# Prologue reordering, PE warm-up matmuls and rescheduled per-batch engine streams in a hand-synchronised gated attention and FFN block

A Trainium2 kernel in raw Bass, reviewed for correctness before it was run.

## The reference

~~~python
import numpy as np
import jax
import jax.numpy as jnp
def _softmax(x, axis=-1):
    return jax.nn.softmax(x, axis=axis)
def _gelu(x):
    return jax.nn.gelu(x, approximate=True)
def _silu(x):
    return jax.nn.silu(x)
def _sigmoid(x):
    return jax.nn.sigmoid(x)
def _layernorm(x, axis=-1, eps=1e-05):
    m = jnp.mean(x, axis=axis, keepdims=True)
    v = jnp.var(x, axis=axis, keepdims=True)
    return (x - m) / jnp.sqrt(v + eps)
def _scatter_add(tgt, idx, src, axis=0):
    return tgt.at[idx].add(src)
def _segment_sum(src, seg, n):
    return jax.ops.segment_sum(src, seg, n)
kernel_name = 'mk_flamingo_gated_d1_seqx_r4_50b054'
def setup_inputs(seed: int=0):
    np.random.seed(seed)
    _w = jnp.asarray
    def _rec_inputs():
        import jax
        import jax.numpy as jnp
        _rk = jax.random.key(seed)
        x = 7.22e-05 + 1 * jax.random.normal(jax.random.fold_in(_rk, 1), (4, 512, 512), jnp.float32)
        _lenS = 512 - jax.random.randint(jax.random.fold_in(_rk, 7), (4,), 0, max(1, 512 // 4) + 1, jnp.int32)
        _lenS2 = 512 - jax.random.randint(jax.random.fold_in(_rk, 8), (4,), 0, max(1, 512 // 4) + 1, jnp.int32)
        _ctx_1024P = jax.random.normal(jax.random.fold_in(_rk, 11), (4, 16, 256), jnp.float32)
        _ctx_1024c = jax.random.dirichlet(jax.random.fold_in(_rk, 511), 0.3 * jnp.ones((16,), jnp.float32), (4, 512))
        _ctx_1024t = jnp.einsum('bsk,bkd->bsd', _ctx_1024c, _ctx_1024P)
        _ctx_1024t = _ctx_1024t * jax.lax.rsqrt(jnp.mean(jnp.square(_ctx_1024t)) + 1e-12) * 0.953939
        ctx_1024 = 2.81802e-05 + 1.00001 * (_ctx_1024t + 0.3 * jax.random.normal(jax.random.fold_in(_rk, 611), (4, 512, 256), jnp.float32))
        _g = jax.random.normal(jax.random.fold_in(_rk, 9001), (2, 1), jnp.float32)
        _g = jnp.sign(_g) * jnp.maximum(jnp.abs(_g), 1.0) + (_g == 0) * 1.0
        g_xattn = _g[0]
        g_ffn = _g[1]
        return (x, ctx_1024, g_xattn, g_ffn)
    x, ctx_1024, g_xattn, g_ffn = _rec_inputs()
    def _L0_xattn_setup():
        import jax, jax.numpy as jnp
        import numpy as np
        key = jax.random.key(seed)
        ks = jax.random.split(key, 6)
        B, L, N, C, D = (8, 128, 512, 256, 128)
        return {'teacher_logits': jax.random.normal(ks[0], (B, L, N), dtype=jnp.float32), 'teacher_features': jax.random.normal(ks[1], (B, N, C), dtype=jnp.float32), 'Wq': jax.random.normal(ks[2], (D, C), dtype=jnp.float32) * (1.0 / np.sqrt(C)), 'bq': jnp.zeros((D,), dtype=jnp.float32), 'Wk': jax.random.normal(ks[3], (D, C), dtype=jnp.float32) * (1.0 / np.sqrt(C)), 'bk': jnp.zeros((D,), dtype=jnp.float32)}
    _L0_xattn_all = _L0_xattn_setup()
    _L0_xattn_in = {k: v for k, v in _L0_xattn_all.items() if k in ('Wq', 'bq', 'Wk', 'bk')}
    del _L0_xattn_all
    def _L0_ffn_setup():
        import jax, jax.numpy as jnp
        import numpy as np
        EPS = 1e-07
        CURVATURE = 1.0
        MAX_NORM_RATIO = 0.99
        B, L, N, K = (4, 512, 512, 512)
        def _ternary_init(key, n, k):
            rand = jax.random.normal(key, (n, k), dtype=jnp.float32)
            threshold = 0.5 * jnp.mean(jnp.abs(rand))
            return jnp.where(rand > threshold, 1.0, jnp.where(rand < -threshold, -1.0, 0.0)).astype(jnp.float32)
        key = jax.random.key(seed)
        kx, kw = jax.random.split(key)
        x = jax.random.normal(kx, (B, L, N), dtype=jnp.float32)
        weight = _ternary_init(kw, N, K)
        scale = jnp.full((K,), 1.0 / np.sqrt(N), dtype=jnp.float32)
        return {'x': x, 'weight': weight, 'scale': scale}
    _L0_ffn_all = _L0_ffn_setup()
    _L0_ffn_in = {k: v for k, v in _L0_ffn_all.items() if k in ('weight', 'scale')}
    del _L0_ffn_all
    return {'x': x, 'ctx_1024': ctx_1024, 'g_xattn': g_xattn, 'g_ffn': g_ffn, 'L0_xattn_Wq': _L0_xattn_in['Wq'], 'L0_xattn_bq': _L0_xattn_in['bq'], 'L0_xattn_Wk': _L0_xattn_in['Wk'], 'L0_xattn_bk': _L0_xattn_in['bk'], 'L0_ffn_weight': _L0_ffn_in['weight'], 'L0_ffn_scale': _L0_ffn_in['scale']}
def reference(x, ctx_1024, g_xattn, g_ffn, L0_xattn_Wq, L0_xattn_bq, L0_xattn_Wk, L0_xattn_bk, L0_ffn_weight, L0_ffn_scale):
    import jax
    import jax.numpy as jnp
    def _L0_xattn_ref(teacher_logits, teacher_features, Wq, bq, Wk, bk):
        import jax, jax.numpy as jnp
        import numpy as np
        query = jnp.einsum('bnc,dc->bnd', teacher_features, Wq) + bq
        key = jnp.einsum('bnc,dc->bnd', teacher_features, Wk) + bk
        energy = jnp.einsum('bnd,bmd->bnm', query, key)
        attention = jax.nn.softmax(energy, axis=-1)
        x_m = jnp.einsum('bln,bmn->blm', teacher_logits, attention)
        return x_m
    def _L0_ffn_ref(x, weight, scale):
        import jax, jax.numpy as jnp
        import numpy as np
        EPS = 1e-07
        CURVATURE = 1.0
        MAX_NORM_RATIO = 0.99
        B, L, N, K = (4, 512, 512, 512)
        def _ternary_init(key, n, k):
            rand = jax.random.normal(key, (n, k), dtype=jnp.float32)
            threshold = 0.5 * jnp.mean(jnp.abs(rand))
            return jnp.where(rand > threshold, 1.0, jnp.where(rand < -threshold, -1.0, 0.0)).astype(jnp.float32)
        sqrt_c = jnp.sqrt(jnp.float32(CURVATURE))
        out = jnp.einsum('bln,nk->blk', x, weight) * scale
        v_norm = jnp.maximum(jnp.linalg.norm(out, axis=-1, keepdims=True), EPS)
        scaled_norm = sqrt_c * v_norm
        out = out * (jnp.tanh(scaled_norm) / (scaled_norm + EPS))
        max_norm = MAX_NORM_RATIO / sqrt_c
        o_norm = jnp.maximum(jnp.linalg.norm(out, axis=-1, keepdims=True), EPS)
        out = out * jnp.minimum(max_norm / o_norm, 1.0)
        return out.astype(x.dtype)
    x = x + jnp.tanh(g_xattn[0]) * _L0_xattn_ref(_layernorm(x, axis=-1), ctx_1024, L0_xattn_Wq, L0_xattn_bq, L0_xattn_Wk, L0_xattn_bk)
    x = x + jnp.tanh(g_ffn[0]) * _L0_ffn_ref(_layernorm(x, axis=-1), L0_ffn_weight, L0_ffn_scale)
    return x
_drawn_inputs = setup_inputs
def setup_inputs(seed=0):
    import zlib
    import numpy as np
    out = dict(_drawn_inputs(seed))
    spreads = {'L0_xattn_bq': (0.0, 0.1),
     'L0_xattn_bk': (0.0, 0.1),
     'L0_ffn_scale': (0.04419417306780815, 0.2)}
    factors = {}
    for name, (base, spread) in spreads.items():
        noise = np.random.default_rng([zlib.crc32(name.encode()), seed]).standard_normal(out[name].shape)
        drawn = base * np.exp(spread * noise) if base else spread * noise
        out[name] = jnp.asarray(drawn.astype(out[name].dtype))
    for name, factor in factors.items():
        out[name] = (out[name] * factor).astype(out[name].dtype)
    return out
~~~

## The kernel before

This version passed the check below.

~~~python
from contextlib import ExitStack
import concourse.bass as bass
from concourse import mybir
F32 = mybir.dt.float32
F32R = mybir.dt.float32r
ALU = mybir.AluOpType
ACT = mybir.ActivationFunctionType
AX_X = mybir.AxisListType.X
LN_EPS = 1e-5
NORM_EPS = 1e-7
MAX_NORM = 0.99
TURNS_PROLOGUE = ["W", "C0", "C1", "X0", "X1", "P0", "P1", "P2", "P3"]
TURNS_BODY = ["X2", "C0", "C1", "X3", "Z0", "X0", "Z1", "X1", "Z2", "Z3", "P0", "P1", "P2", "P3"]
TURNS_LAST = ["X2", "X3", "Z0", "Z1", "Z2", "Z3"]
def gated_block(nc, x, ctx, g_xattn, g_ffn, wq, bq, wk, bk, w, scale, out):
    P = 128
    B, S, N = x.shape
    C = ctx.shape[2]
    D = wq.shape[0]
    T = S // P
    CT = C // P
    assert (T, CT, D, N, S) == (4, 2, P, T * P, T * P)
    LAST = B - 1
    def turn(b, name):
        if b is None:
            k = TURNS_PROLOGUE.index(name)
            return k % 2, k + 1
        names = TURNS_LAST if isinstance(b, int) and b == LAST else TURNS_BODY
        k = names.index(name)
        return (len(TURNS_PROLOGUE) + k) % 2, len(TURNS_PROLOGUE) + len(TURNS_BODY) * b + k + 1
    with ExitStack() as stack:
        def sbuf(name, shape, dt=F32):
            return stack.enter_context(nc.sbuf_tensor(name, shape, dt))
        def psum(name):
            return stack.enter_context(nc.psum_tensor(name, [P, 512], F32))
        def sem(name):
            return stack.enter_context(nc.semaphore(name))
        x_rows = sbuf("x_rows", [P, T, N])
        ctx_rows = sbuf("ctx_rows", [P, T, C])
        wqk_rows = sbuf("wqk_rows", [P, 2 * C])
        w_rows = sbuf("w_rows", [P, T, N])
        scale_all = sbuf("scale_all", [P, N])
        b_q = sbuf("b_q", [P, 1])
        b_k = sbuf("b_k", [P, 1])
        gates = sbuf("gates", [P, 2])
        tanh_gates = sbuf("tanh_gates", [P, 2])
        ident = sbuf("ident", [P, P])
        half = sbuf("half", [P, T])
        minus_half = sbuf("minus_half", [P, T])
        wqk_hi, wqk_lo = (sbuf(f"wqk_{s}", [P, 2 * C], F32R) for s in ("hi", "lo"))
        ct_hi, ct_lo = (sbuf(f"ct_{s}", [P, CT, S], F32R) for s in ("hi", "lo"))
        qk_hi, qk_lo = (sbuf(f"qk_{s}", [P, 2, S], F32R) for s in ("hi", "lo"))
        pt_hi, pt_lo = (sbuf(f"pt_{s}", [P, T, S], F32R) for s in ("hi", "lo"))
        xt_hi, xt_lo = (sbuf(f"xt_{s}", [P, 2, N], F32R) for s in ("hi", "lo"))
        zt_hi, zt_lo = (sbuf(f"zt_{s}", [P, 2, N], F32R) for s in ("hi", "lo"))
        w_hi, w_lo = (sbuf(f"w_{s}", [P, T, N], F32R) for s in ("hi", "lo"))
        probs = sbuf("probs", [P, T, S])
        probs_n = sbuf("probs_n", [P, T, S])
        xn = sbuf("xn", [P, T, N])
        y_rows = sbuf("y_rows", [P, T, N])
        z_rows = sbuf("z_rows", [P, 2, N])
        t_rows = sbuf("t_rows", [P, T, N])
        squares = sbuf("squares", [P, N])
        neg_max, exp_sum, inv_sum = (sbuf(n, [P, T]) for n in ("neg_max", "exp_sum", "inv_sum"))
        x_bn, y_bn = (sbuf(n, [P, T, 6]) for n in ("x_bn", "y_bn"))
        x_mv, y_mv = (sbuf(n, [P, T, 2]) for n in ("x_mv", "y_mv"))
        x_ve, x_rstd, x_nm = (sbuf(n, [P, T]) for n in ("x_ve", "x_rstd", "x_nm"))
        y_ve, y_rstd, y_nm = (sbuf(n, [P, T]) for n in ("y_ve", "y_rstd", "y_nm"))
        sq_sum, norm, v_norm, v_eps, v_inv, v_tanh, f_exp, o_raw, o_norm, o_inv, clip, f_all = (
            sbuf(n, [P, T]) for n in ("sq_sum", "norm", "v_norm", "v_eps", "v_inv", "v_tanh", "f_exp",
                                      "o_raw", "o_norm", "o_inv", "clip", "f_all"))
        turn_ps = [psum(f"turn_ps{i}") for i in range(2)]
        front_ps = [psum(f"front_ps{i}") for i in range(2)]
        pv_ps = [psum(f"pv_ps{i}") for i in range(2)]
        ffn_ps = [psum(f"ffn_ps{i}") for i in range(2)]
        ctx_in, wqk_in, small_in, w_in, scale_in = (sem(n) for n in ("ctx_in", "wqk_in", "small_in", "w_in", "scale_in"))
        x_in = [sem(f"x_in{l}") for l in range(T)]
        stored = [sem(f"stored{l}") for l in range(T)]
        turned, hi_done, lo_done = sem("turned"), sem("hi_done"), sem("lo_done")
        consts_done, ident_done, gates_done = sem("consts_done"), sem("ident_done"), sem("gates_done")
        w_hi_done, w_lo_done = sem("w_hi_done"), sem("w_lo_done")
        qk_done, qk_hi_done, qk_lo_done = sem("qk_done"), sem("qk_hi_done"), sem("qk_lo_done")
        energy_done, max_done, exp_done, inv_done, probs_done = (
            sem(n) for n in ("energy_done", "max_done", "exp_done", "inv_done", "probs_done"))
        x_bn_done, x_mv_done, x_ve_done, x_rstd_done, x_nm_done, xn_done = (
            sem(n) for n in ("x_bn_done", "x_mv_done", "x_ve_done", "x_rstd_done", "x_nm_done", "xn_done"))
        pv_done, y_done, y_bn_done, y_mv_done, y_ve_done, y_rstd_done, y_nm_done, z_done = (
            sem(n) for n in ("pv_done", "y_done", "y_bn_done", "y_mv_done", "y_ve_done", "y_rstd_done", "y_nm_done",
                             "z_done"))
        ffn_done, t_done, sq_done, final_done = (sem(n) for n in ("ffn_done", "t_done", "sq_done", "final_done"))
        norm_done, v_norm_done, v_eps_done, v_inv_done, v_tanh_done, f_exp_done, o_raw_done, o_norm_done, o_inv_done, \
            clip_done, gated_done, f_done = (sem(n) for n in ("norm_done", "v_norm_done", "v_eps_done", "v_inv_done", "v_tanh_done",
                                                  "f_exp_done", "o_raw_done", "o_norm_done", "o_inv_done",
                                                  "clip_done", "gated_done", "f_done"))
        block = stack.enter_context(nc.Block())
        @block.sync
        def _(sp):
            def load_ctx(b):
                if not isinstance(b, int) or b > 0:
                    sp.wait_ge(turned, turn(b - 2, "C1")[1] if not isinstance(b, int) or b > 1 else turn(None, "C1")[1])
                sp.dma_start(ctx_rows[:, :, :], ctx[b].rearrange("(t p) c -> p t c", p=P)).then_inc(ctx_in, 16)
            def load_x(b, l):
                if not isinstance(b, int) or b > 0:
                    sp.wait_ge(y_done, T * (b - 1) + l + 1)
                sp.dma_start(x_rows[:, l, :], x[b, l * P:(l + 1) * P, :]).then_inc(x_in[l], 16)
            def store(b, l):
                sp.wait_ge(final_done, T * b + l + 1)
                sp.dma_start(out[b, l * P:(l + 1) * P, :], t_rows[:, l, :]).then_inc(stored[l], 16)
            def body(b, first=False, front=True):
                if front:
                    load_ctx(b + 1)
                for l in range(T):
                    if front:
                        load_x(b + 1, l)
                    if l == 1 and not first:
                        store(b - 1, 2)
                        store(b - 1, 3)
                store(b, 0)
                store(b, 1)
            load_ctx(0)
            for l in range(T):
                load_x(0, l)
            sp.dma_start(w_rows[:, :, :], w.rearrange("(t p) n -> p t n", p=P)).then_inc(w_in, 16)
            sp.dma_start(scale_all[:, :], scale.rearrange("(a n) -> a n", a=1).to_broadcast([P, N])).then_inc(scale_in, 16)
            body(0, first=True)
            with sp.Fori(1, LAST) as b:
                body(b)
            body(LAST, front=False)
            store(LAST, 2)
            store(LAST, 3)
            for l in range(T):
                sp.wait_ge(stored[l], 16 * B)
        @block.gpsimd
        def _(pool):
            def count(value):
                return value if isinstance(value, int) else pool.to_reg(value)
            def layer_norm_x(b, l):
                n = count(T * b + l + 1)
                pool.wait_ge(consts_done, 2)
                pool.wait_ge(x_mv_done, n)
                pool.tensor_scalar(x_ve[:, l:l + 1], x_mv[:, l, 1:2], LN_EPS, 0.0, ALU.add, ALU.add).then_inc(x_ve_done, 1)
                pool.tensor_scalar(x_nm[:, l:l + 1], x_mv[:, l, 0:1], -1.0, 0.0, ALU.mult, ALU.add).then_inc(x_nm_done, 1)
                pool.wait_ge(x_ve_done, n)
                pool.tensor_tensor(x_rstd[:, l:l + 1], x_ve[:, l:l + 1], minus_half[:, 0:1], ALU.pow).then_inc(x_rstd_done, 1)
                pool.wait_ge(consts_done, 2)
                pool.wait_ge(x_nm_done, n)
                pool.wait_ge(x_rstd_done, n)
                pool.tensor_scalar(xn[:, l, :], x_rows[:, l, :], x_nm[:, l:l + 1], x_rstd[:, l:l + 1],
                                   ALU.add, ALU.mult).then_inc(xn_done, 1)
            def layer_norm_y(b, l):
                n = count(T * b + l + 1)
                pool.wait_ge(consts_done, 2)
                pool.wait_ge(y_mv_done, n)
                pool.tensor_scalar(y_ve[:, l:l + 1], y_mv[:, l, 1:2], LN_EPS, 0.0, ALU.add, ALU.add).then_inc(y_ve_done, 1)
                pool.tensor_scalar(y_nm[:, l:l + 1], y_mv[:, l, 0:1], -1.0, 0.0, ALU.mult, ALU.add).then_inc(y_nm_done, 1)
                pool.wait_ge(y_ve_done, n)
                pool.tensor_tensor(y_rstd[:, l:l + 1], y_ve[:, l:l + 1], minus_half[:, 0:1], ALU.pow).then_inc(y_rstd_done, 1)
                pool.wait_ge(consts_done, 2)
                pool.wait_ge(y_nm_done, n)
                pool.wait_ge(y_rstd_done, n)
                pool.tensor_scalar(z_rows[:, l % 2, :], y_rows[:, l, :], y_nm[:, l:l + 1], y_rstd[:, l:l + 1],
                                   ALU.add, ALU.mult).then_inc(z_done, 1)
            def normalize(b, m):
                n = count(T * b + m + 1)
                pool.wait_ge(gates_done, 1)
                pool.wait_ge(inv_done, n)
                pool.tensor_scalar(probs_n[:, m, :], probs[:, m, :], inv_sum[:, m:m + 1], tanh_gates[:, 0:1],
                                   ALU.mult, ALU.mult).then_inc(probs_done, 1)
            def ffn_norm(b, h):
                c, n = slice(2 * h, 2 * h + 2), count(2 * b + h + 1)
                pool.wait_ge(sq_done, T * b + 2 * h + 2)
                pool.tensor_tensor(norm[:, c], sq_sum[:, c], half[:, c], ALU.pow).then_inc(norm_done, 1)
                pool.wait_ge(consts_done, 2)
                pool.wait_ge(norm_done, n)
                pool.tensor_scalar(v_norm[:, c], norm[:, c], NORM_EPS, 0.0, ALU.max, ALU.add).then_inc(v_norm_done, 1)
                pool.tensor_scalar(v_eps[:, c], norm[:, c], NORM_EPS, NORM_EPS, ALU.max, ALU.add).then_inc(v_eps_done, 1)
            def ffn_exp(b, h):
                c, n = slice(2 * h, 2 * h + 2), count(2 * b + h + 1)
                pool.wait_ge(v_inv_done, n)
                pool.wait_ge(v_tanh_done, n)
                pool.tensor_tensor(f_exp[:, c], v_tanh[:, c], v_inv[:, c], ALU.mult).then_inc(f_exp_done, 1)
                pool.wait_ge(f_exp_done, n)
                pool.tensor_tensor(o_raw[:, c], norm[:, c], f_exp[:, c], ALU.mult).then_inc(o_raw_done, 1)
                pool.wait_ge(consts_done, 2)
                pool.wait_ge(o_raw_done, n)
                pool.tensor_scalar(o_norm[:, c], o_raw[:, c], NORM_EPS, 0.0, ALU.max, ALU.add).then_inc(o_norm_done, 1)
            def ffn_factor(b, h):
                c, n = slice(2 * h, 2 * h + 2), count(2 * b + h + 1)
                pool.wait_ge(consts_done, 2)
                pool.wait_ge(o_inv_done, n)
                pool.tensor_scalar(clip[:, c], o_inv[:, c], MAX_NORM, 1.0, ALU.mult, ALU.min).then_inc(clip_done, 1)
                pool.wait_ge(consts_done, 2)
                pool.wait_ge(clip_done, n)
                pool.tensor_scalar(clip[:, c], clip[:, c], tanh_gates[:, 1:2], 1.0, ALU.mult, ALU.mult).then_inc(gated_done, 1)
                pool.wait_ge(gated_done, n)
                pool.tensor_tensor(f_all[:, c], clip[:, c], f_exp[:, c], ALU.mult).then_inc(f_done, 1)
            def body(b, first=False, front=True):
                if not first:
                    ffn_norm(b - 1, 1)
                    ffn_exp(b - 1, 1)
                layer_norm_y(b, 0)
                if not first:
                    ffn_factor(b - 1, 1)
                layer_norm_y(b, 1)
                if front:
                    layer_norm_x(b + 1, 0)
                    layer_norm_x(b + 1, 1)
                layer_norm_y(b, 2)
                if front:
                    layer_norm_x(b + 1, 2)
                    normalize(b + 1, 0)
                    normalize(b + 1, 1)
                layer_norm_y(b, 3)
                if front:
                    normalize(b + 1, 2)
                    normalize(b + 1, 3)
                    layer_norm_x(b + 1, 3)
                ffn_norm(b, 0)
                ffn_exp(b, 0)
                ffn_factor(b, 0)
            pool.memset(ident[:, :], 0.0).then_inc(ident_done, 1)
            pool.memset(half[:, :], 0.5).then_inc(consts_done, 1)
            pool.memset(minus_half[:, :], -0.5).then_inc(consts_done, 1)
            pool.wait_ge(ident_done, 1)
            pool.affine_select(out=ident[:, :], in_=ident[:, :], compare_op=ALU.not_equal, fill=1.0, base=0,
                               pattern=[[-1, P]], channel_multiplier=1).then_inc(ident_done, 1)
            layer_norm_x(0, 0)
            layer_norm_x(0, 1)
            for m in range(T):
                normalize(0, m)
            layer_norm_x(0, 2)
            layer_norm_x(0, 3)
            body(0, first=True)
            with pool.Fori(1, LAST) as b:
                body(b)
            body(LAST, front=False)
            ffn_norm(LAST, 1)
            ffn_exp(LAST, 1)
            ffn_factor(LAST, 1)
        @block.scalar
        def _(act):
            def hi(b, name, dst):
                bank, n = turn(b, name)
                act.wait_ge(turned, n)
                act.activation(dst, turn_ps[bank][:, :], ACT.Copy).then_inc(hi_done, 1)
            def hi_x(b, l):
                hi(b, f"X{l}", xt_hi[:, l % 2, :])
            def hi_z(b, l):
                hi(b, f"Z{l}", zt_hi[:, l % 2, :])
            def hi_p(b, j):
                hi(b, f"P{j}", pt_hi[:, j, :])
            def project_hi(b):
                for i, bias in ((0, b_q), (1, b_k)):
                    act.wait_ge(qk_done, 2 * b + i + 1)
                    act.activation(qk_hi[:, i, :], front_ps[i][:, :], ACT.Identity, bias=bias[:, 0:1]).then_inc(qk_hi_done, 1)
            def exp(b, m):
                act.wait_ge(max_done, T * b + m + 1)
                act.activation(probs[:, m, :], front_ps[m % 2][:, :], ACT.Exp, bias=neg_max[:, m:m + 1],
                               accum_out=exp_sum[:, m:m + 1]).then_inc(exp_done, 1)
            def square(b, l):
                act.wait_ge(t_done, T * b + l + 1)
                if not isinstance(b, int) or b > 0 or l > 0:
                    act.wait_ge(sq_done, T * b + l)
                act.activation(squares[:, :], t_rows[:, l, :], ACT.Square, accum_out=sq_sum[:, l:l + 1]).then_inc(sq_done, 1)
            def tanh_norm(b, h):
                c = slice(2 * h, 2 * h + 2)
                act.wait_ge(v_norm_done, 2 * b + h + 1)
                act.activation(v_tanh[:, c], v_norm[:, c], ACT.Tanh).then_inc(v_tanh_done, 1)
            def body(b, first=False, front=True):
                if not first:
                    square(b - 1, 3)
                    tanh_norm(b - 1, 1)
                hi_x(b, 2)
                if front:
                    hi(b, "C0", ct_hi[:, 0, :])
                    hi(b, "C1", ct_hi[:, 1, :])
                hi_x(b, 3)
                if front:
                    project_hi(b + 1)
                hi_z(b, 0)
                if front:
                    hi_x(b, 0)
                hi_z(b, 1)
                square(b, 0)
                if front:
                    exp(b + 1, 0)
                    exp(b + 1, 1)
                    hi_x(b, 1)
                    exp(b + 1, 2)
                    exp(b + 1, 3)
                hi_z(b, 2)
                square(b, 1)
                hi_z(b, 3)
                tanh_norm(b, 0)
                square(b, 2)
                if front:
                    for j in range(T):
                        hi_p(b, j)
            act.dma_start(wqk_rows[:, 0:C], wq).then_inc(wqk_in, 16)
            act.dma_start(wqk_rows[:, C:2 * C], wk).then_inc(wqk_in, 16)
            act.dma_start(b_q[:, :], bq.rearrange("(d a) -> d a", a=1)).then_inc(small_in, 16)
            act.dma_start(b_k[:, :], bk.rearrange("(d a) -> d a", a=1)).then_inc(small_in, 16)
            act.dma_start(gates[:, 0:1], g_xattn.rearrange("(a n) -> a n", a=1).to_broadcast([P, 1])).then_inc(small_in, 16)
            act.dma_start(gates[:, 1:2], g_ffn.rearrange("(a n) -> a n", a=1).to_broadcast([P, 1])).then_inc(small_in, 16)
            hi(None, "W", wqk_hi[:, :])
            hi(None, "C0", ct_hi[:, 0, :])
            hi(None, "C1", ct_hi[:, 1, :])
            act.wait_ge(small_in, 64)
            act.activation(tanh_gates[:, :], gates[:, :], ACT.Tanh).then_inc(gates_done, 1)
            project_hi(0)
            for m in range(T):
                exp(0, m)
            hi_x(None, 0)
            hi_x(None, 1)
            for j in range(T):
                hi_p(None, j)
            body(0, first=True)
            with act.Fori(1, LAST) as b:
                body(b)
            body(LAST, front=False)
            square(LAST, 3)
            tanh_norm(LAST, 1)
        @block.vector
        def _(dve):
            def count(value):
                return value if isinstance(value, int) else dve.to_reg(value)
            def lo(b, name, dst, hi_part):
                bank, n = turn(b, name)
                dve.wait_ge(hi_done, n)
                dve.tensor_tensor(dst, turn_ps[bank][:, :], hi_part.bitcast(F32), ALU.subtract).then_inc(lo_done, 1)
            def project_lo(b):
                for i, bias in ((0, b_q), (1, b_k)):
                    dve.wait_ge(qk_hi_done, 2 * b + i + 1)
                    dve.scalar_tensor_tensor(out=qk_lo[:, i, :], in0=front_ps[i][:, :], scalar=bias[:, 0:1],
                                             in1=qk_hi[:, i, :].bitcast(F32), op0=ALU.add, op1=ALU.subtract)\
                       .then_inc(qk_lo_done, 1)
            def stats_x(b, l):
                dve.wait_ge(x_in[l], 16 * (b + 1))
                dve.bn_stats(x_bn[:, l, :], x_rows[:, l, :]).then_inc(x_bn_done, 1)
            def moments_x(b, l):
                n = count(T * b + l + 1)
                dve.wait_ge(small_in, 64)
                dve.wait_ge(x_bn_done, n)
                dve.bn_aggr(x_mv[:, l, :], x_bn[:, l, :]).then_inc(x_mv_done, 1)
            def row_max(b, m):
                dve.wait_ge(energy_done, T * b + m + 1)
                dve.reduce_max(neg_max[:, m:m + 1], front_ps[m % 2][:, :], AX_X, negate=True).then_inc(max_done, 1)
            def row_inverse(b, m):
                dve.wait_ge(exp_done, T * b + m + 1)
                dve.reciprocal(inv_sum[:, m:m + 1], exp_sum[:, m:m + 1]).then_inc(inv_done, 1)
            def add_attention(b, l):
                n = count(T * b + l + 1)
                if not isinstance(b, int) or b > 0:
                    dve.wait_ge(final_done, T * (b - 1) + l + 1)
                dve.wait_ge(pv_done, n)
                dve.tensor_tensor(y_rows[:, l, :], pv_ps[l % 2][:, :], x_rows[:, l, :], ALU.add).then_inc(y_done, 1)
                dve.wait_ge(y_done, n)
                dve.bn_stats(y_bn[:, l, :], y_rows[:, l, :]).then_inc(y_bn_done, 1)
            def moments_y(b, l):
                n = count(T * b + l + 1)
                dve.wait_ge(small_in, 64)
                dve.wait_ge(y_bn_done, n)
                dve.bn_aggr(y_mv[:, l, :], y_bn[:, l, :]).then_inc(y_mv_done, 1)
            def scale_ffn(b, l):
                dve.wait_ge(ffn_done, T * b + l + 1)
                if not isinstance(b, int) or b > 0:
                    dve.wait_ge(stored[l], 16 * b)
                else:
                    dve.wait_ge(scale_in, 16)
                dve.tensor_tensor(t_rows[:, l, :], ffn_ps[l % 2][:, :], scale_all[:, :], ALU.mult).then_inc(t_done, 1)
            def invert_v(b, h):
                c = slice(2 * h, 2 * h + 2)
                dve.wait_ge(v_eps_done, 2 * b + h + 1)
                dve.reciprocal(v_inv[:, c], v_eps[:, c]).then_inc(v_inv_done, 1)
            def invert_o(b, h):
                c = slice(2 * h, 2 * h + 2)
                dve.wait_ge(o_norm_done, 2 * b + h + 1)
                dve.reciprocal(o_inv[:, c], o_norm[:, c]).then_inc(o_inv_done, 1)
            def final(b, l):
                dve.wait_ge(f_done, 2 * b + l // 2 + 1)
                dve.scalar_tensor_tensor(out=t_rows[:, l, :], in0=t_rows[:, l, :], scalar=f_all[:, l:l + 1],
                                         in1=y_rows[:, l, :], op0=ALU.mult, op1=ALU.add).then_inc(final_done, 1)
            def split_w():
                dve.wait_ge(w_in, 16)
                for j in range(T):
                    dve.tensor_copy(w_hi[:, j, :], w_rows[:, j, :]).then_inc(w_hi_done, 1)
                for j in range(T):
                    dve.wait_ge(w_hi_done, j + 1)
                    dve.tensor_tensor(w_lo[:, j, :], w_rows[:, j, :], w_hi[:, j, :].bitcast(F32), ALU.subtract)\
                       .then_inc(w_lo_done, 1)
            def lo_x(b, l):
                lo(b, f"X{l}", xt_lo[:, l % 2, :], xt_hi[:, l % 2, :])
            def lo_z(b, l):
                lo(b, f"Z{l}", zt_lo[:, l % 2, :], zt_hi[:, l % 2, :])
            def lo_c(b, j):
                lo(b, f"C{j}", ct_lo[:, j, :], ct_hi[:, j, :])
            def lo_p(b, j):
                lo(b, f"P{j}", pt_lo[:, j, :], pt_hi[:, j, :])
            def body(b, first=False, front=True):
                if first:
                    split_w()
                else:
                    scale_ffn(b - 1, 3)
                add_attention(b, 0)
                lo_x(b, 2)
                moments_y(b, 0)
                if not first:
                    invert_v(b - 1, 1)
                if front:
                    lo_c(b, 0)
                    lo_c(b, 1)
                if not first:
                    invert_o(b - 1, 1)
                add_attention(b, 1)
                lo_x(b, 3)
                moments_y(b, 1)
                if front:
                    project_lo(b + 1)
                if not first:
                    final(b - 1, 2)
                    final(b - 1, 3)
                if front:
                    stats_x(b + 1, 0)
                lo_z(b, 0)
                if front:
                    moments_x(b + 1, 0)
                    stats_x(b + 1, 1)
                add_attention(b, 2)
                if front:
                    moments_x(b + 1, 1)
                    lo_x(b, 0)
                moments_y(b, 2)
                lo_z(b, 1)
                if front:
                    stats_x(b + 1, 2)
                scale_ffn(b, 0)
                if front:
                    moments_x(b + 1, 2)
                    row_max(b + 1, 0)
                    row_max(b + 1, 1)
                    row_inverse(b + 1, 0)
                    row_inverse(b + 1, 1)
                add_attention(b, 3)
                if front:
                    lo_x(b, 1)
                moments_y(b, 3)
                if front:
                    row_max(b + 1, 2)
                    row_max(b + 1, 3)
                    stats_x(b + 1, 3)
                    row_inverse(b + 1, 2)
                    row_inverse(b + 1, 3)
                    moments_x(b + 1, 3)
                lo_z(b, 2)
                scale_ffn(b, 1)
                lo_z(b, 3)
                invert_v(b, 0)
                scale_ffn(b, 2)
                if front:
                    lo_p(b, 0)
                invert_o(b, 0)
                if front:
                    lo_p(b, 1)
                final(b, 0)
                if front:
                    lo_p(b, 2)
                final(b, 1)
                if front:
                    lo_p(b, 3)
            lo(None, "W", wqk_lo[:, :], wqk_hi[:, :])
            lo_c(None, 0)
            lo_c(None, 1)
            dve.wait_ge(small_in, 64)
            project_lo(0)
            stats_x(0, 0)
            stats_x(0, 1)
            moments_x(0, 0)
            moments_x(0, 1)
            row_max(0, 0)
            row_max(0, 1)
            row_inverse(0, 0)
            row_max(0, 2)
            row_inverse(0, 1)
            row_max(0, 3)
            row_inverse(0, 2)
            row_inverse(0, 3)
            lo_x(None, 0)
            lo_x(None, 1)
            stats_x(0, 2)
            stats_x(0, 3)
            moments_x(0, 2)
            moments_x(0, 3)
            for j in range(T):
                lo_p(None, j)
            body(0, first=True)
            with dve.Fori(1, LAST) as b:
                body(b)
            body(LAST, front=False)
            scale_ffn(LAST, 3)
            invert_v(LAST, 1)
            invert_o(LAST, 1)
            final(LAST, 2)
            final(LAST, 3)
        @block.tensor
        def _(pe):
            def transposes(b, name, sources):
                bank, n = turn(b, name)
                if not isinstance(n, int) or n > 2:
                    pe.wait_ge(lo_done, n - 2)
                for i, source in enumerate(sources):
                    last = pe.transpose(turn_ps[bank][:, i * P:(i + 1) * P], source, ident[:, :])
                last.then_inc(turned, 1)
            def split_product(dst, lhs_hi, lhs_lo, rhs_hi, rhs_lo, start, stop):
                pe.matmul(dst, lhs_hi, rhs_hi, start=start, stop=False)
                pe.matmul(dst, lhs_lo, rhs_hi, start=False, stop=False)
                return pe.matmul(dst, lhs_hi, rhs_lo, start=False, stop=stop)
            def blocks(rows):
                return [rows[:, j * P:(j + 1) * P] for j in range(T)]
            def turn_x(b, b_of_x, l):
                pe.wait_ge(xn_done, T * b_of_x + l + 1)
                transposes(b, f"X{l}", blocks(xn[:, l, :]))
            def turn_z(b, l):
                pe.wait_ge(z_done, T * b + l + 1)
                transposes(b, f"Z{l}", blocks(z_rows[:, l % 2, :]))
            def turn_ctx(b, b_of_ctx, j):
                pe.wait_ge(ctx_in, 16 * (b_of_ctx + 1))
                transposes(b, f"C{j}", [ctx_rows[:, t, j * P:(j + 1) * P] for t in range(T)])
            def turn_probs(b, b_of_p, j):
                if j == 0:
                    pe.wait_ge(probs_done, T * (b_of_p + 1))
                transposes(b, f"P{j}", [probs_n[:, m, j * P:(j + 1) * P] for m in range(T)])
            def project(b_turn, b):
                pe.wait_ge(lo_done, turn(b_turn, "C1")[1])
                for i in range(2):
                    if not isinstance(b, int) or b > 0:
                        pe.wait_ge(exp_done, T * b - 1 + i)
                    for j in range(CT):
                        c = slice((i * CT + j) * P, (i * CT + j + 1) * P)
                        last = split_product(front_ps[i][:, :], wqk_hi[:, c], wqk_lo[:, c], ct_hi[:, j, :],
                                             ct_lo[:, j, :], j == 0, j == CT - 1)
                    last.then_inc(qk_done, 1)
            def energy(b, m):
                if m < 2:
                    pe.wait_ge(qk_lo_done, 2 * (b + 1))
                else:
                    pe.wait_ge(exp_done, T * b + m - 1)
                c = slice(m * P, (m + 1) * P)
                split_product(front_ps[m % 2][:, :], qk_hi[:, 0, c], qk_lo[:, 0, c], qk_hi[:, 1, :], qk_lo[:, 1, :],
                              True, True).then_inc(energy_done, 1)
            def attend(b, l, j, b_before=None):
                if j == 0:
                    pe.wait_ge(lo_done, turn(b_before if l < 2 else b, f"X{l}")[1])
                    if not isinstance(b, int) or b > 0 or l >= 2:
                        pe.wait_ge(y_done, T * b + l - 1)
                if l == 0:
                    pe.wait_ge(lo_done, turn(b_before, f"P{j}")[1])
                c = slice(j * P, (j + 1) * P)
                last = split_product(pv_ps[l % 2][:, :], xt_hi[:, l % 2, c], xt_lo[:, l % 2, c], pt_hi[:, j, :],
                                     pt_lo[:, j, :], j == 0, j == T - 1)
                if j == T - 1:
                    last.then_inc(pv_done, 1)
            def ffn(b, l, j):
                if j == 0:
                    pe.wait_ge(lo_done, turn(b, f"Z{l}")[1])
                    if not isinstance(b, int) or b > 0 or l >= 2:
                        pe.wait_ge(t_done, T * b + l - 1)
                    else:
                        pe.wait_ge(w_lo_done, T)
                c = slice(j * P, (j + 1) * P)
                last = split_product(ffn_ps[l % 2][:, :], zt_hi[:, l % 2, c], zt_lo[:, l % 2, c], w_hi[:, j, :],
                                     w_lo[:, j, :], j == 0, j == T - 1)
                if j == T - 1:
                    last.then_inc(ffn_done, 1)
            def body(b, first=False, front=True):
                before = None if first else b - 1
                for j in range(T):
                    attend(b, 0, j, before)
                turn_x(b, b, 2)
                for j in range(T):
                    attend(b, 1, j, before)
                    if front and j % 2 == 0:
                        turn_ctx(b, b + 1, j // 2)
                turn_x(b, b, 3)
                if front:
                    project(b, b + 1)
                    turn_z(b, 0)
                for j in range(T):
                    attend(b, 2, j)
                if front:
                    turn_x(b, b + 1, 0)
                else:
                    turn_z(b, 0)
                    for j in range(T):
                        attend(b, 3, j)
                for j in range(T):
                    ffn(b, 0, j)
                    if j == 0:
                        turn_z(b, 1)
                if front:
                    energy(b + 1, 0)
                    energy(b + 1, 1)
                    for j in range(T):
                        attend(b, 3, j)
                    turn_x(b, b + 1, 1)
                    energy(b + 1, 2)
                    energy(b + 1, 3)
                for j in range(T):
                    ffn(b, 1, j)
                    if j == 1:
                        turn_z(b, 2)
                for j in range(T):
                    ffn(b, 2, j)
                    if j == 2:
                        turn_z(b, 3)
                for j in range(T):
                    if front:
                        turn_probs(b, b + 1, j)
                    ffn(b, 3, j)
            pe.wait_ge(ident_done, 2)
            pe.wait_ge(wqk_in, 32)
            transposes(None, "W", blocks(wqk_rows))
            turn_ctx(None, 0, 0)
            turn_ctx(None, 0, 1)
            project(None, 0)
            for m in range(T):
                energy(0, m)
            turn_x(None, 0, 0)
            turn_x(None, 0, 1)
            for j in range(T):
                turn_probs(None, 0, j)
            body(0, first=True)
            with pe.Fori(1, LAST) as b:
                body(b)
            body(LAST, front=False)
INS = ["x", "ctx_1024", "g_xattn", "g_ffn", "L0_xattn_Wq", "L0_xattn_bq", "L0_xattn_Wk", "L0_xattn_bk",
       "L0_ffn_weight", "L0_ffn_scale"]
def kernel(**inputs):
    import numpy as np
    import concourse.bacc as bacc
    from concourse.bass_utils import run_bass_kernel_spmd
    nc = bacc.Bacc("TRN2", target_bir_lowering=False, num_devices=1)
    arrays, args = {}, []
    for name in INS:
        a = np.ascontiguousarray(inputs[name])
        if a.ndim == 0:
            a = a.reshape(1)
        arrays[f"in_{name}"] = a
        args.append(nc.dram_tensor(f"in_{name}", a.shape, mybir.dt.from_np(a.dtype), kind="ExternalInput").ap())
    out = nc.dram_tensor("out_0", arrays["in_x"].shape, F32, kind="ExternalOutput").ap()
    gated_block(nc, *args, out)
    r = run_bass_kernel_spmd(nc, [arrays], core_ids=[0])
    return r.results[0]["out_0"]
~~~

## The change

The change aims to shorten the start of the kernel and remove stalls from the steady loop. It warms the PE with ten zero bf16 matmuls, turns the context before the weights, and loads the Exp table early. The first batch's four energy tiles get four PSUM banks, and the first attention tile starts while the probabilities are still being transposed. In the loop body, `stats_y` is split from `add_attention`, and layer-norm statistics, Z turns, exps and stores move so that each engine waits less.

~~~diff
--- before.py
+++ after.py
@@ -8,9 +8,10 @@
 AX_X = mybir.AxisListType.X
 LN_EPS = 1e-5
 NORM_EPS = 1e-7
 MAX_NORM = 0.99
-TURNS_PROLOGUE = ["W", "C0", "C1", "X0", "X1", "P0", "P1", "P2", "P3"]
+WARM_UP = 10
+TURNS_PROLOGUE = ["C0", "C1", "W", "X0", "X1", "P0", "P1", "P2", "P3"]
 TURNS_BODY = ["X2", "C0", "C1", "X3", "Z0", "X0", "Z1", "X1", "Z2", "Z3", "P0", "P1", "P2", "P3"]
 TURNS_LAST = ["X2", "X3", "Z0", "Z1", "Z2", "Z3"]
 def gated_block(nc, x, ctx, g_xattn, g_ffn, wq, bq, wk, bk, w, scale, out):
     P = 128
@@ -43,8 +44,9 @@
         b_q = sbuf("b_q", [P, 1])
         b_k = sbuf("b_k", [P, 1])
         gates = sbuf("gates", [P, 2])
         tanh_gates = sbuf("tanh_gates", [P, 2])
+        warm = sbuf("warm", [P, N], mybir.dt.bfloat16)
         ident = sbuf("ident", [P, P])
         half = sbuf("half", [P, T])
         minus_half = sbuf("minus_half", [P, T])
         wqk_hi, wqk_lo = (sbuf(f"wqk_{s}", [P, 2 * C], F32R) for s in ("hi", "lo"))
@@ -72,13 +74,15 @@
         turn_ps = [psum(f"turn_ps{i}") for i in range(2)]
         front_ps = [psum(f"front_ps{i}") for i in range(2)]
         pv_ps = [psum(f"pv_ps{i}") for i in range(2)]
         ffn_ps = [psum(f"ffn_ps{i}") for i in range(2)]
+        prologue_ps = front_ps + ffn_ps
         ctx_in, wqk_in, small_in, w_in, scale_in = (sem(n) for n in ("ctx_in", "wqk_in", "small_in", "w_in", "scale_in"))
         x_in = [sem(f"x_in{l}") for l in range(T)]
         stored = [sem(f"stored{l}") for l in range(T)]
         turned, hi_done, lo_done = sem("turned"), sem("hi_done"), sem("lo_done")
         consts_done, ident_done, gates_done = sem("consts_done"), sem("ident_done"), sem("gates_done")
+        warm_done = sem("warm_done")
         w_hi_done, w_lo_done = sem("w_hi_done"), sem("w_lo_done")
         qk_done, qk_hi_done, qk_lo_done = sem("qk_done"), sem("qk_hi_done"), sem("qk_lo_done")
         energy_done, max_done, exp_done, inv_done, probs_done = (
             sem(n) for n in ("energy_done", "max_done", "exp_done", "inv_done", "probs_done"))
@@ -111,13 +115,14 @@
                     load_ctx(b + 1)
                 for l in range(T):
                     if front:
                         load_x(b + 1, l)
+                    if l == 0 and not first:
+                        store(b - 1, 0)
+                        store(b - 1, 1)
                     if l == 1 and not first:
                         store(b - 1, 2)
                         store(b - 1, 3)
-                store(b, 0)
-                store(b, 1)
             load_ctx(0)
             for l in range(T):
                 load_x(0, l)
             sp.dma_start(w_rows[:, :, :], w.rearrange("(t p) n -> p t n", p=P)).then_inc(w_in, 16)
@@ -125,10 +130,10 @@
             body(0, first=True)
             with sp.Fori(1, LAST) as b:
                 body(b)
             body(LAST, front=False)
-            store(LAST, 2)
-            store(LAST, 3)
+            for l in range(T):
+                store(LAST, l)
             for l in range(T):
                 sp.wait_ge(stored[l], 16 * B)
         @block.gpsimd
         def _(pool):
@@ -200,11 +205,12 @@
                     ffn_exp(b - 1, 1)
                 layer_norm_y(b, 0)
                 if not first:
                     ffn_factor(b - 1, 1)
+                if front:
+                    layer_norm_x(b + 1, 0)
                 layer_norm_y(b, 1)
                 if front:
-                    layer_norm_x(b + 1, 0)
                     layer_norm_x(b + 1, 1)
                 layer_norm_y(b, 2)
                 if front:
                     layer_norm_x(b + 1, 2)
@@ -223,14 +229,12 @@
             pool.memset(minus_half[:, :], -0.5).then_inc(consts_done, 1)
             pool.wait_ge(ident_done, 1)
             pool.affine_select(out=ident[:, :], in_=ident[:, :], compare_op=ALU.not_equal, fill=1.0, base=0,
                                pattern=[[-1, P]], channel_multiplier=1).then_inc(ident_done, 1)
-            layer_norm_x(0, 0)
-            layer_norm_x(0, 1)
+            for l in range(T):
+                layer_norm_x(0, l)
             for m in range(T):
                 normalize(0, m)
-            layer_norm_x(0, 2)
-            layer_norm_x(0, 3)
             body(0, first=True)
             with pool.Fori(1, LAST) as b:
                 body(b)
             body(LAST, front=False)
@@ -252,11 +256,11 @@
             def project_hi(b):
                 for i, bias in ((0, b_q), (1, b_k)):
                     act.wait_ge(qk_done, 2 * b + i + 1)
                     act.activation(qk_hi[:, i, :], front_ps[i][:, :], ACT.Identity, bias=bias[:, 0:1]).then_inc(qk_hi_done, 1)
-            def exp(b, m):
+            def exp(b, m, banks=front_ps):
                 act.wait_ge(max_done, T * b + m + 1)
-                act.activation(probs[:, m, :], front_ps[m % 2][:, :], ACT.Exp, bias=neg_max[:, m:m + 1],
+                act.activation(probs[:, m, :], banks[m % len(banks)][:, :], ACT.Exp, bias=neg_max[:, m:m + 1],
                                accum_out=exp_sum[:, m:m + 1]).then_inc(exp_done, 1)
             def square(b, l):
                 act.wait_ge(t_done, T * b + l + 1)
                 if not isinstance(b, int) or b > 0 or l > 0:
@@ -286,33 +290,37 @@
                     exp(b + 1, 0)
                     exp(b + 1, 1)
                     hi_x(b, 1)
                     exp(b + 1, 2)
+                hi_z(b, 2)
+                if front:
                     exp(b + 1, 3)
-                hi_z(b, 2)
                 square(b, 1)
                 hi_z(b, 3)
                 tanh_norm(b, 0)
+                if front:
+                    hi_p(b, 0)
                 square(b, 2)
                 if front:
-                    for j in range(T):
+                    for j in range(1, T):
                         hi_p(b, j)
             act.dma_start(wqk_rows[:, 0:C], wq).then_inc(wqk_in, 16)
             act.dma_start(wqk_rows[:, C:2 * C], wk).then_inc(wqk_in, 16)
+            act.preload_act_table(ACT.Exp)
             act.dma_start(b_q[:, :], bq.rearrange("(d a) -> d a", a=1)).then_inc(small_in, 16)
             act.dma_start(b_k[:, :], bk.rearrange("(d a) -> d a", a=1)).then_inc(small_in, 16)
             act.dma_start(gates[:, 0:1], g_xattn.rearrange("(a n) -> a n", a=1).to_broadcast([P, 1])).then_inc(small_in, 16)
             act.dma_start(gates[:, 1:2], g_ffn.rearrange("(a n) -> a n", a=1).to_broadcast([P, 1])).then_inc(small_in, 16)
-            hi(None, "W", wqk_hi[:, :])
             hi(None, "C0", ct_hi[:, 0, :])
             hi(None, "C1", ct_hi[:, 1, :])
+            hi(None, "W", wqk_hi[:, :])
             act.wait_ge(small_in, 64)
             act.activation(tanh_gates[:, :], gates[:, :], ACT.Tanh).then_inc(gates_done, 1)
             project_hi(0)
-            for m in range(T):
-                exp(0, m)
             hi_x(None, 0)
             hi_x(None, 1)
+            for m in range(T):
+                exp(0, m, prologue_ps)
             for j in range(T):
                 hi_p(None, j)
             body(0, first=True)
             with act.Fori(1, LAST) as b:
@@ -341,21 +349,21 @@
                 n = count(T * b + l + 1)
                 dve.wait_ge(small_in, 64)
                 dve.wait_ge(x_bn_done, n)
                 dve.bn_aggr(x_mv[:, l, :], x_bn[:, l, :]).then_inc(x_mv_done, 1)
-            def row_max(b, m):
+            def row_max(b, m, banks=front_ps):
                 dve.wait_ge(energy_done, T * b + m + 1)
-                dve.reduce_max(neg_max[:, m:m + 1], front_ps[m % 2][:, :], AX_X, negate=True).then_inc(max_done, 1)
+                dve.reduce_max(neg_max[:, m:m + 1], banks[m % len(banks)][:, :], AX_X, negate=True).then_inc(max_done, 1)
             def row_inverse(b, m):
                 dve.wait_ge(exp_done, T * b + m + 1)
                 dve.reciprocal(inv_sum[:, m:m + 1], exp_sum[:, m:m + 1]).then_inc(inv_done, 1)
             def add_attention(b, l):
-                n = count(T * b + l + 1)
                 if not isinstance(b, int) or b > 0:
                     dve.wait_ge(final_done, T * (b - 1) + l + 1)
-                dve.wait_ge(pv_done, n)
+                dve.wait_ge(pv_done, T * b + l + 1)
                 dve.tensor_tensor(y_rows[:, l, :], pv_ps[l % 2][:, :], x_rows[:, l, :], ALU.add).then_inc(y_done, 1)
-                dve.wait_ge(y_done, n)
+            def stats_y(b, l):
+                dve.wait_ge(y_done, T * b + l + 1)
                 dve.bn_stats(y_bn[:, l, :], y_rows[:, l, :]).then_inc(y_bn_done, 1)
             def moments_y(b, l):
                 n = count(T * b + l + 1)
                 dve.wait_ge(small_in, 64)
@@ -402,36 +410,41 @@
                 else:
                     scale_ffn(b - 1, 3)
                 add_attention(b, 0)
                 lo_x(b, 2)
-                moments_y(b, 0)
+                stats_y(b, 0)
                 if not first:
                     invert_v(b - 1, 1)
                 if front:
                     lo_c(b, 0)
+                moments_y(b, 0)
+                if front:
                     lo_c(b, 1)
+                    stats_x(b + 1, 0)
                 if not first:
                     invert_o(b - 1, 1)
+                if front:
+                    moments_x(b + 1, 0)
                 add_attention(b, 1)
                 lo_x(b, 3)
+                stats_y(b, 1)
+                if front:
+                    project_lo(b + 1)
                 moments_y(b, 1)
                 if front:
-                    project_lo(b + 1)
+                    stats_x(b + 1, 1)
+                lo_z(b, 0)
+                if front:
+                    moments_x(b + 1, 1)
                 if not first:
                     final(b - 1, 2)
                     final(b - 1, 3)
-                if front:
-                    stats_x(b + 1, 0)
-                lo_z(b, 0)
-                if front:
-                    moments_x(b + 1, 0)
-                    stats_x(b + 1, 1)
                 add_attention(b, 2)
                 if front:
-                    moments_x(b + 1, 1)
                     lo_x(b, 0)
+                stats_y(b, 2)
+                lo_z(b, 1)
                 moments_y(b, 2)
-                lo_z(b, 1)
                 if front:
                     stats_x(b + 1, 2)
                 scale_ffn(b, 0)
                 if front:
@@ -442,21 +455,24 @@
                     row_inverse(b + 1, 1)
                 add_attention(b, 3)
                 if front:
                     lo_x(b, 1)
+                stats_y(b, 3)
+                if front:
+                    row_max(b + 1, 2)
                 moments_y(b, 3)
                 if front:
-                    row_max(b + 1, 2)
                     row_max(b + 1, 3)
+                lo_z(b, 2)
+                if front:
+                    row_inverse(b + 1, 2)
                     stats_x(b + 1, 3)
-                    row_inverse(b + 1, 2)
                     row_inverse(b + 1, 3)
                     moments_x(b + 1, 3)
-                lo_z(b, 2)
                 scale_ffn(b, 1)
                 lo_z(b, 3)
+                scale_ffn(b, 2)
                 invert_v(b, 0)
-                scale_ffn(b, 2)
                 if front:
                     lo_p(b, 0)
                 invert_o(b, 0)
                 if front:
@@ -466,31 +482,25 @@
                     lo_p(b, 2)
                 final(b, 1)
                 if front:
                     lo_p(b, 3)
-            lo(None, "W", wqk_lo[:, :], wqk_hi[:, :])
+            dve.memset(warm[:, :], 0.0).then_inc(warm_done, 1)
             lo_c(None, 0)
             lo_c(None, 1)
-            dve.wait_ge(small_in, 64)
+            lo(None, "W", wqk_lo[:, :], wqk_hi[:, :])
+            for l in range(T):
+                stats_x(0, l)
+                if l > 0:
+                    moments_x(0, l - 1)
+            moments_x(0, T - 1)
             project_lo(0)
-            stats_x(0, 0)
-            stats_x(0, 1)
-            moments_x(0, 0)
-            moments_x(0, 1)
-            row_max(0, 0)
-            row_max(0, 1)
-            row_inverse(0, 0)
-            row_max(0, 2)
-            row_inverse(0, 1)
-            row_max(0, 3)
-            row_inverse(0, 2)
-            row_inverse(0, 3)
             lo_x(None, 0)
             lo_x(None, 1)
-            stats_x(0, 2)
-            stats_x(0, 3)
-            moments_x(0, 2)
-            moments_x(0, 3)
+            for m in range(T):
+                row_max(0, m, prologue_ps)
+                if m > 0:
+                    row_inverse(0, m - 1)
+            row_inverse(0, T - 1)
             for j in range(T):
                 lo_p(None, j)
             body(0, first=True)
             with dve.Fori(1, LAST) as b:
@@ -529,24 +539,24 @@
                 if j == 0:
                     pe.wait_ge(probs_done, T * (b_of_p + 1))
                 transposes(b, f"P{j}", [probs_n[:, m, j * P:(j + 1) * P] for m in range(T)])
             def project(b_turn, b):
-                pe.wait_ge(lo_done, turn(b_turn, "C1")[1])
+                pe.wait_ge(lo_done, turn(b_turn, "C1" if b_turn is not None else "W")[1])
                 for i in range(2):
                     if not isinstance(b, int) or b > 0:
                         pe.wait_ge(exp_done, T * b - 1 + i)
                     for j in range(CT):
                         c = slice((i * CT + j) * P, (i * CT + j + 1) * P)
                         last = split_product(front_ps[i][:, :], wqk_hi[:, c], wqk_lo[:, c], ct_hi[:, j, :],
                                              ct_lo[:, j, :], j == 0, j == CT - 1)
                     last.then_inc(qk_done, 1)
-            def energy(b, m):
-                if m < 2:
+            def energy(b, m, banks=front_ps):
+                if m < len(banks):
                     pe.wait_ge(qk_lo_done, 2 * (b + 1))
                 else:
                     pe.wait_ge(exp_done, T * b + m - 1)
                 c = slice(m * P, (m + 1) * P)
-                split_product(front_ps[m % 2][:, :], qk_hi[:, 0, c], qk_lo[:, 0, c], qk_hi[:, 1, :], qk_lo[:, 1, :],
+                split_product(banks[m % len(banks)][:, :], qk_hi[:, 0, c], qk_lo[:, 0, c], qk_hi[:, 1, :], qk_lo[:, 1, :],
                               True, True).then_inc(energy_done, 1)
             def attend(b, l, j, b_before=None):
                 if j == 0:
                     pe.wait_ge(lo_done, turn(b_before if l < 2 else b, f"X{l}")[1])
@@ -572,15 +582,15 @@
                 if j == T - 1:
                     last.then_inc(ffn_done, 1)
             def body(b, first=False, front=True):
                 before = None if first else b - 1
-                for j in range(T):
+                for j in range(T - 1 if first else 0, T):
                     attend(b, 0, j, before)
                 turn_x(b, b, 2)
                 for j in range(T):
                     attend(b, 1, j, before)
-                    if front and j % 2 == 0:
-                        turn_ctx(b, b + 1, j // 2)
+                    if front and j < CT:
+                        turn_ctx(b, b + 1, j)
                 turn_x(b, b, 3)
                 if front:
                     project(b, b + 1)
                     turn_z(b, 0)
@@ -605,30 +615,35 @@
                     energy(b + 1, 2)
                     energy(b + 1, 3)
                 for j in range(T):
                     ffn(b, 1, j)
-                    if j == 1:
+                    if j == 0:
                         turn_z(b, 2)
                 for j in range(T):
                     ffn(b, 2, j)
-                    if j == 2:
+                    if j == 0:
                         turn_z(b, 3)
                 for j in range(T):
                     if front:
                         turn_probs(b, b + 1, j)
                     ffn(b, 3, j)
+            pe.wait_ge(warm_done, 1)
+            for i in range(WARM_UP):
+                pe.matmul(pv_ps[0][:, :], warm[:, 0:P], warm[:, :], start=i == 0, stop=i == WARM_UP - 1)
             pe.wait_ge(ident_done, 2)
+            turn_ctx(None, 0, 0)
+            turn_ctx(None, 0, 1)
             pe.wait_ge(wqk_in, 32)
             transposes(None, "W", blocks(wqk_rows))
-            turn_ctx(None, 0, 0)
-            turn_ctx(None, 0, 1)
             project(None, 0)
-            for m in range(T):
-                energy(0, m)
             turn_x(None, 0, 0)
             turn_x(None, 0, 1)
+            for m in range(T):
+                energy(0, m, prologue_ps)
             for j in range(T):
                 turn_probs(None, 0, j)
+                if j > 0:
+                    attend(0, 0, j - 1)
             body(0, first=True)
             with pe.Fori(1, LAST) as b:
                 body(b)
             body(LAST, front=False)
~~~

## The check

The check is the build for the chip, then a run in the instruction-level simulator with its race detector on. The run must end, and the outputs must be finite and agree with the reference within bounds. The ways it can end:

A. it passes
B. a data race: two accesses to the same memory (SBUF, PSUM or DRAM) that nothing orders, a PSUM bank conflict among them
C. a semaphore race: a wait that different increments can meet, or an increment or clear that is not ordered with a wait and can change what the wait sees
D. deadlock or hang: instructions wait on each other for ever, whether the build finds the cycle, the simulator stops, or the run times out
E. NaN or inf turns up in an output or on the way
F. wrong values: finite, but they differ from the reference by more than the check allows
G. a read of memory that was never written or still holds another tile's data, or an access out of bounds
H. the build refuses the kernel: no space, an operand or instruction that the hardware rules do not allow, or a check of the builder such as low-precision accumulation
I. the chip stops the program with an error

## The review, before the run

**Turn order.** `turn_ps` relies on PE, ACT and DVE visiting turns in list order.
- The prologue is now C0=1, C1=2, W=3, X0=4, X1=5, P0..P3=6..9, and all three engines follow it.
- The body order X2, C0, C1, X3, Z0, X0, Z1, X1, Z2, Z3, P0..P3 still matches after `turn_ctx` moved to `j < CT` and Z2/Z3 moved to `j == 0`.
- `project(None, 0)` now waits for turn "W" (3), the last of its three inputs.
- `load_ctx(1)` waits `turned >= 2`, which covers both context turns.

**Borrowed banks.** `prologue_ps` puts energies 2 and 3 in `ffn_ps`.
- PE, `row_max` and `exp` all receive the same list.
- The first FFN writes wait on `w_lo_done >= 4`. DVE raises that only after `row_inverse(0, 3)` has seen `exp_done >= 4`. `project(0, 1)` also waits `exp_done` 3 and 4.
- `energy(0, 0..3)` waits `qk_lo_done >= 2`, so both readers of `front_ps` have finished.

**pv_ps[0].** The warm-up group opens and closes on it, with `warm` memset and `warm_done` waited.
- `attend(0, 0, 0)` then starts with `start=True` on the same in-order engine.
- Prologue attends j=0,1,2 wait `lo_done` 6, 7, 8, and `body(0)` does j=3 at 9. Each block runs once, and `pv_done` is raised once.
- The transposes in between go to other banks, so their flags cannot disturb the open group (the Trainium skill, "PSUM — Partial Sum Buffer").

**Removed wait.** `dve.wait_ge(small_in, 64)` before `project_lo(0)` is gone. `moments_x(0, 0..3)` now runs earlier on DVE, and each call contains that wait, so `b_q` and `b_k` are ready.

**Split add_attention.** `stats_y` keeps the same-engine wait `y_done >= T*b+l+1`. `moments_y` still waits `y_bn_done`. `final(b-1, 2)` and `final(b-1, 3)` still precede `add_attention(b, 2)`, which waits `final_done >= 4(b-1)+3`.

**Stores.** `store(b-1, 0..3)` now all sit in SP's body b.
- Stores 0 and 1 follow `load_x(b+1, 0)`. That load waits `y_done >= 4b+1`, which does not depend on a pending store.
- `load_x(b+1, 1)` is issued before `store(b-1, 2)`. DVE can therefore pass `stats_x(b+1, 1)` and reach `final(b-1, 2)`.
- `scale_ffn(b, l)` waits `stored[l] >= 16*b`, so `t_rows` is not overwritten early. The end totals are 64 per slot.

**Buffer reuse.**
- `z_rows[l % 2]`: `lo_z(b, 0)` precedes `add_attention(b, 2)` and `lo_z(b, 1)` precedes `moments_y(b, 3)`. This also holds in the last body, where PE turns Z0 after attend 2.
- `zt`: Z2 follows all of `ffn(b, 0)`, and Z3 follows all of `ffn(b, 1)`.
- `pt_hi[0]`: P0 is turned after the last attend of that batch.
- `x_rows` slot 0: `stats_x(b+1, 0)` waits `x_in[0]`, whose load waits for `add_attention(b, 0)`. Pool's earlier `layer_norm_x(b+1, 0)` is ordered by `x_mv_done`.

**Deadlock.** The riskiest moves are these:
- C1 after attend(b,1,1) needs only lo X2, which needs pv 0.
- hi Z2 before exp 3 needs z 2 and lo Z1, not exp 3. Row maximum 3 precedes lo Z2 on DVE.
- hi P0 before square 2 needs `probs_done >= 4(b+2)`. DVE has issued all four row inverses by then.
- `scale_ffn(b, 2)` before `invert_v(b, 0)` needs ffn 2 and store 2 of the previous batch, neither behind `invert_v`.
- lo Z3 needs hi Z3, behind `square(b, 1)`, which follows `scale_ffn(b, 1)`.

The last body and `body(0)` trace through without a cycle.

**Resources and numerics.** `warm` adds 1 KiB per partition to about 140 KiB. Eight PSUM banks are used as before, and one semaphore is added. The arithmetic is unchanged and the warm-up output is overwritten. Exp and Tanh share a table set (the Trainium skill, "ScalarE: Activation LUTs").

**Least trusted.** `act.preload_act_table(ACT.Exp)` is new, and nothing else in the code confirms that the builder accepts it. After that come the reordered DVE and ACT streams.

Chances: A 86, B 4, C 1, D 3, E 0.5, F 1, G 0.5, H 3.5, I 0.5.

Forecast: A

## The result

The version passed the check.

## Which parts matter

Each of these was run through the same check:

- the change without its part at lines 576 to 631 (from `for j in range(T):`) of the kernel before: deadlocked ("DeadlockException: Deadlock detected! / simulate(): machine quiescent with 61 timeline(s) still parked — deadlock: /   core 0 I-1393: parked on DeviceAcquire { device: Engine { engine: PE, component: WAIT_STAGE }, role: OTHER, parts: DeviceParts { mask: 65535, mode: 0 } }")

## Why

**Turn order across engines.** PE, ACT and DVE share `turn_ps` through the counters `turned`, `hi_done` and `lo_done`. Those counters carry no names, so all three streams must follow `TURNS_PROLOGUE`. After the change C0=1, C1=2, W=3 on every engine.

The run with the PE part left out shows what disagreement costs. PE's old prologue then starts with `transposes(None, "W", blocks(wqk_rows))`, and the new table gives W n=3. Code order in that mix:
- PE: W, then C0, then C1.
- ACT: C0, C1, then W.
- DVE: the `warm` memset, then lo C0, C1, W.

PE stops at `pe.wait_ge(lo_done, n - 2)`, which asks for 1. The first increment of `lo_done` is DVE's `lo_c(None, 0)`, which waits for `hi_done` 1. The first increment of `hi_done` is ACT's hi C0, which waits for `turned` 1. The first increment of `turned` is at the end of PE's W turn, behind the parked wait.

The tool names PE's wait stage, which agrees. It names no semaphore, so this chain is read from the code. The part removed also held the body and attend changes, and the run does not separate those.

**Split attention tile.** The prologue runs `attend(0, 0, j - 1)` for blocks 0 to 2, and `body(0)` starts at `T - 1 if first else 0`. Block 0 carries `start=True`, and only block 3 raises `pv_done`. If the prologue calls were dropped and the shortened range kept, nothing would issue blocks 0 to 2, and block 3 would follow the closed warm-up group without a `start=True` of its own (not run).

**Borrowed `ffn_ps` banks.** `energy`, `row_max` and `exp` must all be given `prologue_ps`, and they are. The first FFN write waits on `w_lo_done`. DVE raises that after `row_inverse(0, 3)`, which waits for `exp_done` 4. Passing the default list to `exp` alone would read tile 0's energies for tile 2 against tile 2's maxima and give wrong values (not run).

**Stores and loads on SP.** `final(b-1, 2)` now stands behind `stats_x(b+1, 1)` on DVE. That call waits for `load_x(b+1, 1)`. SP issues this load before `store(b-1, 2)`, because the store sits under `if l == 1` after the load. With stores 2 and 3 moved ahead of that load, SP would wait for `final_done`, DVE would wait for `x_in[1]`, and neither could move (not run). Stores 0 and 1 carry less risk, since their `final` calls lie in the previous body.

**`t_rows` reuse.** A deferred `store(b-1, l)` still precedes the overwrite, since `scale_ffn(b, l)` waits `stored[l]` at `16 * b`.

**Split statistics.** `stats_y` begins with `dve.wait_ge(y_done, T * b + l + 1)`. Without it no wait would order the read of `y_rows` after the add on the same engine (not run).

**Biases.** The dropped `small_in` wait is covered by the four `moments_x(0, l)` calls now ahead of `project_lo(0)`, each of which contains it.

**Not settled.** The pass shows that the build accepts `preload_act_table`. No run shows which table set it loads, or whether any of the reordering saves time.

## On a chip

The Trainium skill, "ScalarE: Activation LUTs", says that an activation missing from the active table set gives a wrong result with no error, and that the compiler normally places the needed loads. Whether the new `act.preload_act_table(ACT.Exp)` works with that placement on a chip is not shown by a simulator pass, and neither is the speed the warm-up is meant to gain.

## The review in hindsight

The forecast was right. The step that the extra run bears on is the first one: "`turn_ps` relies on PE, ACT and DVE visiting turns in list order", followed by numbering C0=1, C1=2, W=3 and checking all three engines. The run without the PE part deadlocks, and by the code that is where the old PE order meets the new table.

The store step was also sound: it saw that `load_x(b+1, 1)` must be issued before `store(b-1, 2)` for DVE to reach `final(b-1, 2)`.

One real weakness is "The last body and `body(0)` trace through without a cycle", which gives a conclusion without the waits behind it. The place named as least trusted, `act.preload_act_table(ACT.Exp)`, was accepted by the build.

## What to carry to other kernels

When several engines share banks through counting semaphores, a change of order must be made in every stream at once: number the turns and walk each engine against that list. The run that kept the new list and the old PE body and prologue deadlocked; by the code, this already happens at PE's first turn. When work moves within one engine's queue, also find what now stands ahead of it and whether that waits on another queue which waits back.
